# A change to a kernel

A Trainium2 kernel in raw Bass. Each change is traced through the code before it is run; then its result is given, and at the end why.

## The inputs

From the reference program:

~~~python
kernel_name = 'mk_gps_d2_gnn_r16_2b2e33'
~~~

The reference program's inputs, by name, type and shape:

~~~text
x: float32 [3125, 256]
src: int32 [100000]
dst: int32 [100000]
edge_attr_64: float32 [100000, 64]
L0_gnn_Wq: float32 [256, 256]
L0_gnn_Wk: float32 [256, 256]
L0_gnn_Wv: float32 [256, 256]
L0_gnn_W1: float32 [64, 256]
L0_gnn_b1: float32 [256]
L0_gnn_W2: float32 [256, 8]
L0_gnn_b2: float32 [8]
L0_gnn_Wo: float32 [256, 256]
L0_gnn_bo: float32 [256]
L0_mix_w_qkv: float32 [256, 768]
L0_mix_b_qkv: float32 [768]
L0_mix_kln_g: float32 [32]
L0_mix_kln_b: float32 [32]
L0_mix_vln_g: float32 [32]
L0_mix_vln_b: float32 [32]
L0_mix_w1: float32 [256, 256]
L0_mix_b1: float32 [256]
L0_mix_w2: float32 [256, 256]
L0_mix_b2: float32 [256]
L0_ffn_gate_w: float32 [256, 8]
L0_ffn_gate_b: float32 [8]
L0_ffn_w1: float32 [8, 256, 1024]
L0_ffn_b1: float32 [8, 1024]
L0_ffn_w2: float32 [8, 1024, 256]
L0_ffn_b2: float32 [8, 256]
L1_gnn_W1: float32 [256, 256]
L1_gnn_W2: float32 [256, 256]
L1_gnn_b: float32 [256]
L1_mix_Wqkv: float32 [768, 256]
L1_mix_ln1_g: float32 [256]
L1_mix_ln1_b: float32 [256]
L1_mix_W1: float32 [256, 256]
L1_mix_b1: float32 [256]
L1_mix_W2: float32 [256, 256]
L1_mix_b2: float32 [256]
L1_mix_ln2_g: float32 [256]
L1_mix_ln2_b: float32 [256]
L1_ffn_attention_mask: float32 [8, 1, 1, 256]
L1_ffn_wr: float32 [256, 1]
L1_ffn_br: float32 [1]
L1_ffn_w1: float32 [256, 1024]
L1_ffn_b1: float32 [1024]
L1_ffn_w2: float32 [1024, 256]
L1_ffn_b2: float32 [256]
~~~

## The kernel

This version passes the check below. Parts that the changes do not touch are left out, as marked.

~~~python
from contextlib import ExitStack
import concourse.bass as bass
from concourse import mybir
F32 = mybir.dt.float32
BF16 = mybir.dt.bfloat16
F32R = mybir.dt.float32r
I32 = mybir.dt.int32
U16 = mybir.dt.uint16
ALU = mybir.AluOpType
ACT = mybir.ActivationFunctionType
AX_X = mybir.AxisListType.X
N, E, D, H, FE = 3125, 100000, 256, 8, 64
HD = D // H
P = 128
RT = 125
# ... lines 16 to 27 left out
KC = D // P
RW = D + H
PP, PK = 98, 8
# ... lines 31 to 49 left out
EXPERTS, FF = 8, 1024
CAP = -(-5 * N // (4 * EXPERTS))
CAPR = 500
FC = FF // P
# ... lines 54 to 58 left out
class Kept:
    def __init__(self, kept):
        self.kept = kept
def stage(nc, s):
    ctx = ExitStack()
    def sb(name, shape, dt=F32):
        return ctx.enter_context(nc.sbuf_tensor(f"{s}_{name}", shape, dt))
    def ps(name, cols=512):
        return ctx.enter_context(nc.psum_tensor(f"{s}_{name}", [P, cols], F32))
    used = []
    def sem(name, kept=None):
        if kept is not None:
            return kept.enter_context(nc.semaphore(f"{s}_{name}"))
        used.append(ctx.enter_context(nc.semaphore(f"{s}_{name}")))
        return used[-1]
# ... lines 74 to 85 left out
def prepare(nc, K, I):
    ctx, sb, ps, sem = stage(nc, "prep")
    with ctx:
# ... lines 89 to 107 left out
        count = sb("count", [PP, PK])
# ... lines 109 to 152 left out
        cut = sem("cut")
        found_in = [sem(f"found_in{g}", kept=K.kept) for g in range(NG)]
# ... lines 155 to 158 left out
        def _(sp):
            sp.dma_start(dst_i[:], I["dst"].rearrange(e3, p=PP)).then_inc(dst_in, 16)
            for a, b in ((1, PP - 1), (PP - 1, PP)):
                sp.dma_start(prev_i[a:b, :], I["dst"][a * W - 1:b * W - 1].rearrange(e3, p=b - a)).then_inc(dst_in, 16)
            sp.dma_start(prev_i[0:1, 1:W], I["dst"][0:W - 1].rearrange(e3, p=1)).then_inc(dst_in, 16)
# ... lines 164 to 178 left out
            sp.dma_start(K.src_t[:, 0:ET], I["src"]).then_inc(src_in, 16)
# ... lines 180 to 187 left out
        def _(act):
            act.wait_ge(zeroed, 1)
            act.wait_ge(dst_in, 64)
            act.dma_start(K.qc_d.rearrange("(i p) d -> p i d", p=P),
                          zero[:].unsqueeze(1).to_broadcast([P, QR // P, 3 * D])).then_inc(zero_out, 16)
# ... lines 193 to 368 left out
def load_chunks(sp, dst, src, done):
    sp.dma_start(dst, src.rearrange("(c p) n -> p c n", p=P)).then_inc(done, 16)
def load_cols(sp, dst, src, done):
    for c in range(src.shape[0] // P):
        sp.dma_start(dst[:, c:c + 1], src[c * P:(c + 1) * P].rearrange("(p o) -> p o", o=1)).then_inc(done, 16)
def slot_tiles(i, u):
    return i - (u > 0)
class Norm:
    def __init__(self, K, sb, ps, sem):
        self.K = K
        self.eps = sb("ln_eps", [RT, 1])
        self.xn = [sb(f"ln_xn{u}", [RT, D]) for u in range(UN)]
        self.xt = [sb(f"ln_xt{u}", [P, KC, RT]) for u in range(UN)]
        self.stats = sb("ln_stats", [RT, NT, 6])
        self.mv = sb("ln_mv", [RT, NT, 2])
        self.dev = sb("ln_dev", [RT, NT])
        self.rdev = sb("ln_rdev", [RT, NT])
        self.psT = [ps(f"ln_psT{b}") for b in range(2)]
        self.eps_set = sem("ln_eps_set")
        self.step = sem("ln_step")
        self.dev_ready = sem("ln_dev_ready")
        self.xn_ready = sem("ln_xn_ready")
        self.turned = sem("ln_turned")
        self.xt_ready = sem("ln_xt_ready")
    def dve_deviations(self, dve):
        dve.memset(self.eps[:], EPS).then_inc(self.eps_set, 1)
        with dve.Fori(0, NG) as g:
            for u in range(UN):
                i = g * UN + u
                dve.bn_stats(self.stats[:, bass.ds(i, 1), :].rearrange("p o s -> p (o s)"),
                             self.K.x[:, bass.ds(i, 1), :].rearrange("p o d -> p (o d)")).then_inc(self.step, 1)
# ... lines 400 to 448 left out
def node_tables(nc, K, I):
    ctx, sb, ps, sem = stage(nc, "tab")
    with ctx:
# ... lines 452 to 482 left out
        w_in = sem("w_in")
# ... lines 484 to 496 left out
        q_out = [sem(f"q_out{u}", kept=K.kept) for u in range(UN)]
# ... lines 498 to 512 left out
        def _(sp):
# ... lines 514 to 530 left out
            def store(g, again):
                for u in range(UN):
                    i = g * UN + u
                    sp.wait_ge(kv_taken, i + 1)
                    sp.dma_start(K.kv_d[bass.ds(i * RT, RT), :], kvrow[RING[u]][:]).then_inc(kv_out[RING[u]], 16)
# ... lines 536 to 545 left out
        def _(pool):
# ... lines 547 to 559 left out
            pool.tensor_tensor(bres[:].rearrange("p (h d) -> p h d", d=HD), bias.rearrange("p (h d) -> p h d", d=HD),
                               bmean[:].unsqueeze(2).to_broadcast([1, 2 * H, HD]), ALU.subtract).then_inc(bias_cut, 1)
# ... lines 562 to 572 left out
            def affine(g, i, u, again):
# ... lines 574 to 576 left out
                for t in range(2):
                    pool.tensor_tensor(sca[:, t * H:(t + 1) * H, :], nrm[RING[u]][:, t * H:(t + 1) * H, :],
                                       gam[:, t:t + 1, :].to_broadcast([RT, H, HD]), ALU.mult).then_inc(sca_ready, 1)
# ... lines 580 to 582 left out
                for t in range(2):
                    pool.tensor_tensor(kvn[RING[u]][:, t * D:(t + 1) * D].rearrange("p (h d) -> p h d", h=H),
                                       sca[:, t * H:(t + 1) * H, :],
                                       bet[:, t:t + 1, :].to_broadcast([RT, H, HD]), ALU.add).then_inc(kvn_ready, 1)
# ... lines 587 to 594 left out
        def _(dve):
# ... lines 596 to 605 left out
            def invert(g, i, u, again):
# ... lines 607 to 611 left out
                dve.tensor_tensor(nrm[RING[u]][:], psM[RING[u]][0:RT, :].rearrange("p (h d) -> p h d", d=HD),
                                  hrdev[:].unsqueeze(2).to_broadcast([RT, 2 * H, HD]), ALU.mult).then_inc(nrm_ready, 1)
# ... lines 614 to 626 left out
            def lowest(g, i, u, again):
                if again:
                    dve.wait_ge(q_out[u], 16 * g)
                dve.tensor_copy(qidx[u][:], K.place[:, bass.ds(i, 1)]).then_inc(q_placed, 1)
# ... lines 631 to 722 left out
def edge_attention(nc, K, I):
    ctx, sb, ps, sem = stage(nc, "edge")
    with ctx:
        SW = 7 * H
        NW = 2
        w1 = sb("w1", [P, D])
# ... lines 729 to 731 left out
        b2 = sb("b2", [P, 1])
# ... lines 733 to 762 left out
        both = sb("both", [RT, D])
# ... lines 764 to 773 left out
        rows_in = [[sem(f"rows_in{p}{q}", kept=K.kept) for q in range(NQ)] for p in range(2)]
# ... lines 775 to 816 left out
        def _(sp):
            def load_windows(X, s):
# ... lines 819 to 821 left out
                for t in range(QT):
                    sp.dma_start(qw[:, s, t, :], K.qc_d[bass.ds(at[t], P), :], cond=at[1] < NARROW).then_inc(qw_in[s], 16)
# ... lines 824 to 833 left out
            for half in range(2):
                sp.dma_start(w1[half * FE:(half + 1) * FE, :], I["L0_gnn_W1"]).then_inc(w1_in, 16)
# ... lines 836 to 900 left out
        def _(pool):
# ... lines 902 to 904 left out
            def add_biases(it):
                if isinstance(it, int) and it == 0:
                    pool.wait_ge(obias_in, 32)
                    pool.tensor_tensor(both[:], obias[:, 0, :], obias[:, 1, :], ALU.add).then_inc(both_ready, 1)
                    pool.wait_ge(both_ready, 1)
                xi = K.x[:, bass.ds(it, 1), :].rearrange("p o d -> p (o d)")
                pool.tensor_tensor(xi, xi, both[:], ALU.add).then_inc(biased, 1)
# ... lines 912 to 930 left out
        def _(dve):
            def indices(G, p):
                dve.tensor_copy(idx[p][:], K.src_t[:, bass.ds(G * GT, GT)]).then_inc(idx_ready, 1)
            def slot_marks(X, s, g):
# ... lines 935 to 937 left out
                dve.tensor_tensor(slots[s % 2][:], sgb[h][:, (s % 2) * QT * EW:(s % 2 + 1) * QT * EW],
                                  K.rowb[:].to_broadcast([P, QT * EW]), ALU.is_equal).then_inc(slots_ready, 1)
# ... lines 940 to 961 left out
            def less_max(G):
                dve.wait_ge(gmx_ready, G + 1)
                dve.tensor_tensor(st[:], st[:], gmx[:], ALU.subtract).then_inc(dif_ready, 1)
                dve.tensor_copy(K.mfirst[:, bass.ds(G, 1)], gmx[:, 0:1]).then_inc(max_kept, 1)
                dve.tensor_copy(K.mlast[:, bass.ds(G, 1)], fmx[:, EW - 1:EW]).then_inc(max_kept, 1)
            def mix_values(it):
                dve.wait_ge(mix_mm, 4 * it + 2)
                dve.tensor_tensor(mr[:], ps_m[:, 0:KC * RT].rearrange("p (c n) -> p c n", c=KC),
                                  K.xt[:, :, bass.ds(it * RT, RT)], ALU.add).then_inc(mix_dve, 1)
# ... lines 971 to 992 left out
            def turn(it):
                for p in group_parts(it):
                    G = 2 * it + p
                    more = there(G + 1, EG)
                    for q in range(NQ):
# ... lines 998 to 1008 left out
                        dve.tensor_tensor(vals[q % 2][:, :, 0:D].rearrange("e t (h d) -> e t h d", h=H),
                                          kv[p][:, q * QT:(q + 1) * QT, D:2 * D].rearrange("e t (h d) -> e t h d", h=H),
                                          exg[:, q * QT * H:(q + 1) * QT * H].rearrange("e (t h) -> e t h", t=QT)
                                          .unsqueeze(3).to_broadcast([EW, QT, H, HD]), ALU.mult).then_inc(vals_ready, 1)
# ... lines 1013 to 1033 left out
        def _(act):
            act.wait_ge(w1_in, W1_IN)
            def hidden(G, half, k):
# ... lines 1037 to 1039 left out
                act.activation(hid[:, c, :, par, :], ps_h[n % 2][:].rearrange("p (b e) -> p b e", b=4),
                               ACT.Relu, bias=b1[:, c:c + 1]).then_inc(hid_ready, 1)
            def scores(G):
                act.wait_ge(st_done, G + 1)
                wait(act, ex_ready, G)
                act.activation(st[:], ps_s[:, 0:EW], ACT.Identity, bias=b2[:]).then_inc(st_ready, 1)
# ... lines 1046 to 1121 left out
        def _(pe):
            pe.wait_ge(w1_in, W1_IN)
            def hidden(G, half, k):
# ... lines 1125 to 1129 left out
                pe.matmul(ps_h[n % 2][:], w1[par * FE:(par + 1) * FE, c * P:(c + 1) * P],
# ... lines 1131 to 1162 left out
            def mix_query(it):
# ... lines 1164 to 1166 left out
                for co in range(KC):
                    for c in range(KC):
                        m = pe.matmul(ps_m[:, co * RT:(co + 1) * RT], mwq[:, c, co * P:(co + 1) * P],
                                      K.xt[:, c, bass.ds(it * RT, RT)], start=c == 0, stop=c == KC - 1)
# ... lines 1171 to 1248 left out
def join_attention(nc, K, I):
    ctx, sb, ps, sem = stage(nc, "join")
    with ctx:
# ... lines 1252 to 1288 left out
        kept = sem("kept")
# ... lines 1290 to 1300 left out
        bidx_in = sem("bidx_in", kept=K.kept)
        base_in = sem("base_in", kept=K.kept)
# ... lines 1303 to 1308 left out
        base_out = sem("base_out", kept=K.kept)
        row_in = [sem(f"row_in{g}", kept=K.kept) for g in range(NG)]
# ... lines 1311 to 1316 left out
        block = ctx.enter_context(nc.Block())
        @block.sync
        def _(sp):
            sp.dma_start(K.mfirst_d, K.mfirst[:]).then_inc(kept, 16)
            sp.dma_start(K.mlast_d, K.mlast[:]).then_inc(kept, 16)
# ... lines 1322 to 1325 left out
            sp.wait_ge(kept, 32)
            for dst, src in ((first, K.mfirst_d), (last, K.mlast_d)):
                sp.dma_start(dst[:].rearrange("h (t g) -> h t g", t=GT), src.rearrange("(t h) g -> h t g", h=H)).then_inc(t_in, 16)
# ... lines 1329 to 1358 left out
        def _(dve):
# ... lines 1360 to 1416 left out
            for k in range(EK):
                dve.tensor_tensor(rhs[:, k, 0:D].rearrange("p (h d) -> p h d", h=H),
                                  edge0[:, k, 0:D].rearrange("p (h d) -> p h d", h=H),
                                  K.join[:, k, 0:H].unsqueeze(2).to_broadcast([EP, H, HD]), ALU.mult).then_inc(rhs_ready, 1)
# ... lines 1421 to 1425 left out
            for k in range(EK):
                dve.wait_ge(joined, k + 1)
                J = psS[k % 3][0:EP, :]
                dve.tensor_tensor(base[:, k, 0:D].rearrange("p (h d) -> p h d", h=H),
                                  base[:, k, 0:D].rearrange("p (h d) -> p h d", h=H),
                                  J[:, RW:JW].unsqueeze(2).to_broadcast([EP, H, HD]), ALU.mult).then_inc(scaled, 1)
# ... lines 1432 to 1434 left out
            def mean(i):
# ... lines 1436 to 1444 left out
                dve.scalar_tensor_tensor(out=outn[b][:].rearrange("p (h d) -> p h d", h=H),
                                         in0=row[:, i, 0:D].rearrange("p (h d) -> p h d", h=H), scalar=K.has[:, i:i + 1],
                                         in1=rden[b][:].unsqueeze(2).to_broadcast([RT, H, HD]),
# ... lines 1448 to 1471 left out
        def _(pe):
# ... lines 1473 to 1498 left out
                    pe.wait_ge(x_ready, i - 1)
                for c in range(KC):
                    m = pe.matmul(psO[i % 2][0:RT, 0:D], outt[i % 2][:, c, :], wo[:, c, :], start=c == 0, stop=c == KC - 1)
                m.then_inc(out_done, 1)
            pe.wait_ge(wo_in, 16)
            for i in range(NT + 1):
                if i < NT:
# ... lines 1506 to 1512 stand in the diff
        gb = sb("gb", [RT, EXPERTS])
        zero = sb("zero", [RT, 4, D])
        xall = sb("xall", [RT, NT, D])
        eps = sb("eps", [RT, 1])
        stats = sb("stats", [RT, NT, 6])
        mv = sb("mv", [RT, NT, 2])
        dev = sb("dev", [RT, NT])
        rdev = sb("rdev", [RT, NT])
        xt = [sb(f"xt{u}", [P, KC, RT]) for u in range(UN)]
        TE = [RT, NT, EXPERTS]
        logit = sb("logit", TE)
        power = sb("power", TE)
        GE = [RT, UN, EXPERTS]
# ... lines 1526 to 1529 left out
        EG_ = [RT, EXPERTS, UN]
# ... lines 1531 to 1535 left out
        base = sb("base", [RT, EXPERTS])
# ... lines 1537 to 1540 left out
        kept = sb("kept", [RT, NT])
# ... lines 1542 to 1548 left out
        w_in = sem("w_in")
# ... lines 1550 to 1566 left out
        placed = sem("placed", kept=K.kept)
        block = ctx.enter_context(nc.Block())
        flat = "p e i -> p (e i)"
        W = EXPERTS * UN
        @block.sync
        def _(sp):
            load_chunks(sp, gw[:], I["L0_ffn_gate_w"], w_in)
            sp.dma_start(gb[:], bcast_row(I["L0_ffn_gate_b"], RT)).then_inc(w_in, 16)
# ... lines 1575 to 1580 stand in the diff
            pool.iota(eid_i[:], [[0, UN], [1, EXPERTS]], base=-EXPERTS, channel_multiplier=0).then_inc(consts, 1)
            pool.memset(keep[:], 1.0).then_inc(consts, 1)
            pool.memset(base[:], 0.0).then_inc(consts, 1)
            pool.wait_ge(consts, 4)
            pool.memset(keep[:, :, 0:1], 0.0).then_inc(consts, 1)
            pool.wait_ge(zeroed, 16 * EXPERTS)
            for g in range(NG):
                pool.wait_ge(routed, g + 1)
                pool.nop(nofuse=True)
                for i in range(g * UN, (g + 1) * UN):
                    pool.indirect_dma_start(K.ebuf_d, bass.IndirectOffsetOnAxis(ap=place[:, i:i + 1], axis=0), xall[:, i, :], None,
                                            bounds_check=EXPERTS * CAPR - 1, oob_is_err=False).then_inc(placed, 16)
            pool.wait_ge(placed, 16 * NT)
        @block.vector
        def _(dve):
# ... lines 1596 to 1617 left out
            def keep_logits(g):
                for i in range(g * UN, (g + 1) * UN):
                    dve.wait_ge(l_done, i + 1)
                    dve.tensor_tensor(logit[:, i, :], psL[i % 2][0:RT, 0:EXPERTS], gb[:], ALU.add).then_inc(l_ready, 1)
            def route(g):
# ... lines 1623 to 1626 left out
                then(dve.tensor_tensor(lg, lg, big[:, own].unsqueeze(2).to_broadcast(GE), ALU.subtract))
# ... lines 1628 to 1630 left out
                dve.tensor_tensor(hote[:].rearrange("p e i -> p i e"), eid[:], best[:, own].unsqueeze(2).to_broadcast(GE),
                                  ALU.is_equal).then_inc(chosen, 1)
                also(dve.tensor_scalar(expert[:, own], best[:, own], float(EXPERTS), float(CAPR), ALU.add, ALU.mult))
# ... lines 1634 to 1638 left out
                then(dve.tensor_tensor(run[:], run[:], base[:].unsqueeze(2).to_broadcast(EG_), ALU.add))
# ... lines 1640 to 1645 left out
                also(dve.tensor_scalar(kept[:, own], pos[:, own], float(CAP), None, ALU.is_lt))
# ... lines 1647 to 1649 left out
                then(dve.scalar_tensor_tensor(out=slot[:, own], in0=kept[:, own], scalar=-float(EXPERTS * CAPR), in1=slot[:, own],
                                              op0=ALU.mult, op1=ALU.add))
                dve.tensor_scalar(place[:, own], slot[:, own], float(EXPERTS * CAPR), None, ALU.add).then_inc(routed, 1)
# ... lines 1653 to 1670 left out
            then(dve.tensor_tensor(K.prob[:], K.prob[:], kept[:], ALU.mult))
# ... lines 1672 to 1692 left out
        def _(pe):
# ... lines 1694 to 1701 left out
            def logits(i):
# ... lines 1703 to 1705 left out
                for c in range(KC):
                    m = pe.matmul(psL[i % 2][0:RT, 0:EXPERTS], xt[i % UN][:, c, :], gw[:, c, :], start=c == 0, stop=c == KC - 1)
                m.then_inc(l_done, 1)
            def count(g):
# ... lines 1710 to 1714 left out
            for i in range(NT):
# ... lines 1716 to 1718 left out
                if i % UN == 1 and i > UN:
                    count(i // UN - 1)
            count(NG - 1)
class Items:
    def __init__(self, K, I, sb, sem):
        self.K, self.I = K, I
        W = PK * EW
        self.ri = sb("it_ri", [PP, W], I32)
        self.sg = sb("it_sg", [PP, W], BF16)
        self.ends = sb("it_ends", [P, ET])
        self.pick = sb("it_pick", [PP, PK, PW], BF16)
        self.src = sb("it_src", [PP, W])
        self.u = sb("it_u", [P, IB, EW])
        self.hi = sb("it_hi", [PP, W])
        self.number = sb("it_number", [P, IB])
        self.down = sb("it_down", [P, IB])
        self.tile = sb("it_tile", [P, IB])
        self.tile_i = sb("it_tile_i", [P, IB], I32)
        self.junk = sb("it_junk", [P, ET], BF16)
        self.off = sb("it_off", [P, IB])
        self.row_v = sb("it_row_v", [P, IB])
        self.bad = sb("it_bad", [P, IB, EW])
        self.loaded = sem("it_loaded")
        self.step = sem("it_step")
        self.counted = sem("it_counted")
        self.picked = sem("it_picked")
        self.kept = sem("it_kept", kept=K.kept)
        self.rows_in = sem("it_rows_in", kept=K.kept)
        self.coded = sem("it_coded")
    def sp_loads(self, sp):
        K, e3 = self.K, "(p k) -> p k"
# ... lines 1750 to 1753 left out
    def dve_rows(self, dve):
        K = self.K
# ... lines 1756 to 1766 left out
        hi, src = self.hi[:], self.src[:]
        then(dve.tensor_copy(src, self.ri[:]))
        then(dve.tensor_scalar(hi, src, -float(RT // 2), 1.0 / RT, ALU.add, ALU.mult))
# ... lines 1770 to 1773 left out
        also(dve.scalar_tensor_tensor(out=self.pick[:, :, 2 * EW:PW], in0=hi.rearrange(k3, j=EW), scalar=-float(RT),
                                      in1=src.rearrange(k3, j=EW), op0=ALU.mult, op1=ALU.add))
# ... lines 1776 to 1792 left out
    def pool_codes(self, pool):
        K = self.K
        pool.wait_ge(self.step, 8)
        pool.dma_start(K.pick_d.rearrange("(p k) w -> p k w", p=PP), self.pick[:]).then_inc(self.kept, 16)
# ... lines 1797 to 1801 left out
        pool.wait_ge(self.kept, 16)
# ... lines 1803 to 1809 left out
        pool.tensor_tensor(self.u[:], K.pk[:, :, 0:EW], self.off[:].unsqueeze(2).to_broadcast([P, IB, EW]),
                           ALU.add).then_inc(self.coded, 1)
        pool.wait_ge(self.coded, 2)
        pool.tensor_tensor(self.bad[:], self.u[:], self.u[:], ALU.mult).then_inc(self.coded, 1)
        pool.wait_ge(self.coded, 3)
        pool.tensor_scalar(self.bad[:], self.bad[:], 1.5, FAR, ALU.is_gt, ALU.mult).then_inc(self.coded, 1)
        pool.tensor_tensor(self.u[:], self.u[:], K.pk[:, :, EW:2 * EW], ALU.add).then_inc(self.coded, 1)
# ... lines 1817 to 1822 stand in the diff
        self.K = K
        self.lo = [sb(f"deg_lo{b}", [EW, self.CT, RT], BF16) for b in range(2)]
        self.hi = [sb(f"deg_hi{b}", [EW, self.CT, self.HW], BF16) for b in range(2)]
        self.part = sb("deg_part", [P, RT])
        self.pick = sb("deg_pick", [P, NT])
        self.folded = sem("deg_folded")
        self.parted = sem("deg_parted")
        self.ps = ps("deg_ps")
        self.marked = sem("deg_marked")
        self.counted = sem("deg_counted")
    def dve_marks(self, dve, e, k, p, static):
        c = e * self.CH + k
        b = (p * self.CH + k) % 2
        tiles = bass.ds(c * self.CT, self.CT)
        if not static or c >= 2:
            dve.wait_ge(self.counted, c - 1)
        for marks, digit, n in ((self.lo, self.K.src_lo, RT), (self.hi, self.K.src_hi, self.HW)):
            dve.tensor_tensor(marks[b][:], self.K.colb[:, 0:n].unsqueeze(1).to_broadcast([EW, self.CT, n]),
                              digit[:, tiles].unsqueeze(2).to_broadcast([EW, self.CT, n]), ALU.is_equal
                              ).then_inc(self.marked, 1)
    def pe_count(self, pe, e, k, p, static):
# ... lines 1844 to 1846 left out
        for j in range(self.CT):
            q = j % 4
            m = pe.matmul(self.ps[self.HW * q:self.HW * (q + 1), 0:RT], self.hi[b][:, j, :], self.lo[b][:, j, :],
                          start=static and c == 0 and j < 4,
                          stop=static and c == EXPERTS * self.CH - 1 and j >= self.CT - 4, skip_group_check=True)
        m.then_inc(self.counted, 1)
    def dve_keep(self, dve):
# ... lines 1854 to 1859 left out
        dve.wait_ge(self.counted, EXPERTS * self.CH)
# ... lines 1861 to 1867 left out
class Final:
    def __init__(self, K, tiles, rt, out, sb, sem):
        self.K, self.tiles, self.rt, self.out = K, tiles, rt, out
        self.row = K.xrow[0:rt, 0:tiles, :]
        self.own = K.xt[0:rt].rearrange("p c n -> p (c n)")[:, 0:tiles * (D + 2)].rearrange("p (t d) -> p t d", d=D + 2)
        self.node = sb("end_node", [rt, tiles], I32)
        self.kept = sem("end_kept")
        self.sorted = sem("end_sorted", kept=K.kept)
        self.own_in = sem("end_own_in")
        self.node_ready = sem("end_node_ready")
        self.row_ready = sem("end_row_ready")
        self.row_out = sem("end_row_out", kept=K.kept)
    def sp_rows(self, sp):
        for g in range(NG):
            sp.dma_start(self.out[g * UN * RT:(g + 1) * UN * RT, :].rearrange("(t p) d -> p t d", p=RT),
                         self.K.xw[:, g * UN:(g + 1) * UN, 0:D]).then_inc(self.kept, 16)
        sp.wait_ge(self.sorted, 16 * NT)
        sp.dma_start(self.own, self.K.sel_d.rearrange("(t p) d -> p t d", p=self.rt)).then_inc(self.own_in, 16)
    def pool_rows(self, pool):
# ... lines 1887 to 1890 left out
        pool.wait_ge(self.kept, 16 * NG)
# ... lines 1892 to 1898 left out
    def dve_row(self, dve, Y, y, bias, y_ready):
        dve.tensor_tensor(self.row[:, Y, :], y, bias[:, 0:D], ALU.add).then_inc(y_ready, 1)
        first = self.tiles - 2 * UT
        if Y < first:
            return
        if Y == first:
            dve.wait_ge(self.own_in, 16)
            dve.tensor_copy(self.node[:], self.own[:, :, D + 1]).then_inc(self.node_ready, 1)
        n = Y - first
        for Z in range(3 * n, 3 * n + 3) if n < UT else (Y,):
# ... lines 1909 to 1915 stand in the diff
    shared = not callable(weights)
# ... lines 1917 to 1927 stand in the diff
        y = [sb(f"y{b}", [rt, D]) for b in range(2)]
        b1u = sb("b1u", [P, FC])
# ... lines 1930 to 1937 stand in the diff
        rows_in = [sem(f"rows_in{b}") for b in range(2)]
        turned = sem("turned")
        rowt_ready = sem("rowt_ready")
        hid_done = sem("hid_done")
        hid_ready = sem("hid_ready")
        y_done = sem("y_done")
        y_ready = sem("y_ready")
        y_out = [sem(f"y_out{b}") for b in range(2)]
        end = Final(K, units * MT, rt, dst, sb, sem) if final else None
        degrees = Degrees(K, sb, ps, sem) if count else None
        items = Items(K, I, sb, sem) if count else None
        block = ctx.enter_context(nc.Block())
        def w_slot(p):
            return 0 if shared else p
        def pairs(eng, turn):
            last = units // 2 - 1
            turn(0, False, True)
            if last > 1:
                with eng.Fori(1, last) as it:
                    turn(it, True, True)
            turn(last, True, False)
        @block.sync
        def _(sp):
# ... lines 1961 to 1975 stand in the diff
            if final:
                end.sp_rows(sp)
            def turn(it, more):
                for p in range(2):
                    e = it * 2 + p
                    if more:
                        sp.wait_ge(turned, KC * (e + 1))
                        load_rows(e + 2, p)
                    for t in range(0 if final else MT):
                        Y = e * MT + t
                        sp.wait_ge(y_ready, Y + 1)
                        sp.dma_start(dst[bass.ds(Y * rt, rt), :], y[t % 2][:]).then_inc(y_out[t % 2], 16)
                    if more and not shared:
                        load_weights(e + 2, p)
            with sp.Fori(0, units // 2 - 1) as it:
                turn(it, True)
            turn(units // 2 - 1, False)
            for b in range(0 if final else 2):
                sp.wait_ge(y_out[b], 16 * units * MT // 2)
        @block.gpsimd
        def _(pool):
            if count:
                items.pool_codes(pool)
            if final:
                end.pool_rows(pool)
        @block.tensor
        def _(pe):
            pe.wait_ge(b_in, 32)
            pe.transpose(psT[0][:, 0:nb * FC], b1r[:], K.ident[0:nb * FC, 0:nb * FC]).then_inc(b1_turned, 1)
            pe.wait_ge(b1_ready, 1)
            def turn_rows(e, p, it, first):
                pe.wait_ge(rows_in[p], 16 * (it + 1))
                for c in range(KC):
                    if not first:
                        pe.wait_ge(rowt_ready, KC * (e - 1) + c + 1)
                    for t in range(MT):
                        m = pe.transpose(psT[c][:, t * rt:(t + 1) * rt], rows[p][:, t, c * P:(c + 1) * P], K.ident[0:rt, 0:rt])
                    m.then_inc(turned, 1)
            def turn(it, again, more):
                if not again:
                    turn_rows(0, 0, 0, True)
                for p in range(2):
                    e = it * 2 + p
                    pe.wait_ge(w_in[w_slot(p)], 32 if shared else 32 * (it + 1))
                    pe.wait_ge(rowt_ready, KC * (e + 1))
                    for f in range(FC):
                        if again or p or f >= 2:
                            pe.wait_ge(hid_ready, FC * e + f - 1)
                        for c in range(KC):
                            m = pe.matmul(psH[f % 2][:, 0:UR], w1[w_slot(p)][:, c, f * P:(f + 1) * P], rowt[p][:, c, :],
                                          start=c == 0, stop=c == KC - 1)
                        m.then_inc(hid_done, 1)
                        if count and f in (2, 4, 5, 7):
# ... lines 2029 to 2031 left out
                    pe.wait_ge(hid_ready, FC * (e + 1))
                    for t in range(MT):
                        if again or p or t >= 2:
                            pe.wait_ge(y_ready, MT * e + t - 1)
                        for f in range(FC):
                            m = pe.matmul(psY[t % 2][0:rt, 0:D], hid[:, f, t * rt:(t + 1) * rt], w2[w_slot(p)][:, f, :],
                                          start=f == 0, stop=f == FC - 1)
                        m.then_inc(y_done, 1)
                        if count and t:
                            degrees.pe_count(pe, e, 3 + t, p, isinstance(e, int))
            pairs(pe, turn)
            if count:
                degrees.pe_fold(pe)
        @block.scalar
        def _(act):
            def turn(it, again, more):
                for p in range(2):
                    e = it * 2 + p
                    act.wait_ge(bu_ready, e + 1)
                    for f in range(FC):
                        act.wait_ge(hid_done, FC * e + f + 1)
# ... lines 2053 to 2055 left out
        def _(dve):
            dve.wait_ge(b1_turned, 1)
            dve.tensor_copy(b1[:], psT[0][:, 0:nb * FC]).then_inc(b1_ready, 1)
            dve.wait_ge(b1_ready, 1)
            def keep_turned(e, p, again):
                for c in range(KC):
                    dve.wait_ge(turned, KC * e + c + 1)
                    if again:
                        dve.wait_ge(hid_done, FC * (e - 1))
                    dve.tensor_copy(rowt[p][:, c, :], psT[c][:, 0:UR]).then_inc(rowt_ready, 1)
            def turn(it, again, more):
                if not again:
                    keep_turned(0, 0, False)
                for p in range(2):
                    e = it * 2 + p
                    if again or p:
                        dve.wait_ge(hid_ready, FC * e)
                        dve.wait_ge(y_done, MT * e)
                    eb = 0 if shared else e
                    dve.tensor_copy(b1u[:], b1[:, bass.ds(eb * FC, FC)]).then_inc(bu_ready, 1)
                    if count:
# ... lines 2077 to 2085 left out
                    for t in range(MT):
                        Y = e * MT + t
                        if count and t < 3:
                            degrees.dve_marks(dve, e, 4 + t, p, isinstance(e, int))
                        dve.wait_ge(y_done, Y + 1)
                        if final:
                            end.dve_row(dve, Y, psY[t % 2][0:rt, 0:D], b2, y_ready)
# ... lines 2093 to 2095 left out
                        dve.tensor_tensor(y[t % 2][:], psY[t % 2][0:rt, 0:D], b2[:, bass.ds(eb * D, D)], ALU.add
                                          ).then_inc(y_ready, 1)
                    if count and not again:
                        items.dve_tiles(dve, 2 * p, 3)
            pairs(dve, turn)
            if count:
                degrees.dve_keep(dve)
def message_tables(nc, K, I):
    ctx, sb, ps, sem = stage(nc, "mtab")
    with ctx:
# ... lines 2106 to 2129 left out
        w_in = sem("w_in")
        row_in = [sem(f"row_in{u}", kept=K.kept) for u in range(UN)]
# ... lines 2132 to 2160 left out
        block = ctx.enter_context(nc.Block())
# ... lines 2162 to 2173 left out
        def _(pool):
            def gather(i):
# ... lines 2176 to 2178 left out
                pool.indirect_dma_start(row[i % UN][:], None, K.ey_d, bass.IndirectOffsetOnAxis(ap=K.slot[:, i:i + 1], axis=0)
# ... lines 2180 to 2199 left out
            for s in range(STEPS):
                for part, lag in ((second, NORM + 1), (third, NORM + 2)):
                    if tile_of(s, lag) is not None:
                        part(s - lag)
                i = tile_of(s, CLEAN - UN + 1)
                if i is not None and i >= UN:
                    gather(i)
        @block.vector
        def _(dve):
# ... lines 2209 to 2254 left out
            for s in range(STEPS):
                n = tile_of(s, NORM)
                if n is not None and n % UN == 0:
                    inverse(n // UN)
                for part, lag in ((normalise, NORM), (finite, CLEAN), (values, VALUES), (limit, CLEAN), (aggregate, MOMENTS), (merge, CLEAN),
                                  (keys, KEYS), (add, CLEAN), (measure, CLEAN)):
                    if tile_of(s, lag) is not None:
# ... lines 2262 to 2272 left out
        def _(act):
# ... lines 2274 to 2308 left out
            for s in range(STEPS):
                n = tile_of(s, NORM)
                if n is not None and n % UN == 0:
                    deviation(n // UN)
                for part, lag in ((scale, CLEAN), (keep_turned, NORM), (first, NORM), (values, VALUES), (second, NORM + 2),
                                  (exponential, VALUES)):
                    if tile_of(s, lag) is not None:
                        part(s - lag)
        @block.tensor
        def _(pe):
# ... lines 2319 to 2349 left out
            for s in range(STEPS + 1):
                for part, lag in ((accumulate, SUM), (turn, NORM), (key_value, KV)):
                    if tile_of(s, lag) is not None:
                        part(s - lag)
def edge_messages(nc, K, I):
    ctx, sb, ps, sem = stage(nc, "msg")
    with ctx:
# ... lines 2357 to 2365 left out
        b2 = sb("b2", [RT, D])
# ... lines 2367 to 2387 left out
        w_in = sem("w_in")
# ... lines 2389 to 2440 left out
        def _(sp):
# ... lines 2442 to 2444 left out
            sp.dma_start(b2[:], bcast_row(I["L1_mix_b2"], RT)).then_inc(w_in, 16)
            def turn(it):
                for gl in range(GL):
                    g = it * GL + gl
                    sp.wait_ge(row_ready, g + 1)
                    sp.dma_start(K.part1_d[bass.ds(g * GR, GR), :], rows[gl % 3][:].bitcast(I32)).then_inc(rows_out[gl % 3], 16)
# ... lines 2451 to 2454 left out
        def _(pe):
# ... lines 2456 to 2464 left out
            def count(g, gl, b):
# ... lines 2466 to 2538 left out
        def _(pool):
            pool.wait_ge(w_in, W_IN)
            def add_bias(it, what, j, later):
                T = it * UN + j - later
                if what == "hidden":
                    pool.wait_ge(x1_turned, T + 1)
                    pool.tensor_tensor(x1[held(j - later)][:], x1[held(j - later)][:], b2[:], ALU.add).then_inc(residual, 1)
# ... lines 2546 to 2608 left out
        def _(dve):
            dve.memset(eps[:], EPS).then_inc(w_in, 1)
            dve.tensor_copy(twice[:], K.colb[:, 0:RT].unsqueeze(2).to_broadcast([EW, RT, 2])).then_inc(twice_ready, 1)
# ... lines 2612 to 2618 left out
            def marks(g, j):
# ... lines 2620 to 2622 left out
                for out, width, digit in ((lom[j], RT, lo_t), (com[j], IC, code_t)):
                    dve.tensor_tensor(out[:], twice[:, 0:width, :].unsqueeze(1).to_broadcast([EW, n2, width, 2]),
                                      digit[:, bass.ds(g * GI + i0, 2 * n2)].rearrange("e (k j) -> e k j", j=2).unsqueeze(2)
                                      .to_broadcast([EW, n2, width, 2]), ALU.is_equal).then_inc(marked, 1)
# ... lines 2627 to 2629 left out
            def mix(it, what, j, later):
# ... lines 2631 to 2671 left out
                if what == "norm2":
# ... lines 2673 to 2678 left out
                    xo = K.x[:, bass.ds(T, 1), :].rearrange("p o d -> p (o d)")
# ... lines 2680 to 2695 left out
def join_messages(nc, K, I):
    ctx, sb, ps, sem = stage(nc, "mjoin")
    with ctx:
        w1 = sb("w1", [P, KC, D])
        w2 = sb("w2", [P, KC, D])
# ... lines 2701 to 2722 left out
        w_in = sem("w_in")
# ... lines 2724 to 2728 left out
        edge_in = sem("edge_in", kept=K.kept)
        base_in = sem("base_in", kept=K.kept)
        joined = sem("joined")
        base_ready = sem("base_ready")
        base_out = sem("base_out", kept=K.kept)
        row_in = [sem(f"row_in{g}", kept=K.kept) for g in range(NG)]
# ... lines 2735 to 2745 left out
        block = ctx.enter_context(nc.Block())
        @block.sync
        def _(sp):
            sp.dma_start(drow[:], bcast_row(K.dfirst_d, EP)).then_inc(drow_in, 16)
            load_chunks(sp, w1[:], I["L1_gnn_W1"], w_in)
            load_chunks(sp, w2[:], I["L1_gnn_W2"], w_in)
# ... lines 2752 to 2860 left out
        def _(pe):
# ... lines 2862 to 2881 left out
            def products(i):
# ... lines 2883 to 2886 left out
                for k, w in enumerate((w1, w2)):
# ... lines 2888 to 2897 left out
def route_topk(nc, K, I):
    ctx, sb, ps, sem = stage(nc, "topk")
    with ctx:
# ... lines 2901 to 2939 left out
        w_in = sem("w_in")
# ... lines 2941 to 2955 left out
        placed = sem("placed", kept=K.kept)
        block = ctx.enter_context(nc.Block())
# ... lines 2958 to 2986 left out
        def _(dve):
# ... lines 2988 to 3000 left out
            def weigh(g):
# ... lines 3002 to 3004 left out
                dve.tensor_tensor(prod[g % 2][:], xall[:, g * UN:(g + 1) * UN, :], wr[:].unsqueeze(1).to_broadcast([RT, UN, D]),
# ... lines 3006 to 3034 left out
            then(dve.tensor_tensor(flip[:], flip[:], under[:].unsqueeze(2).to_broadcast([RT, NT, 2]), ALU.mult))
            then(dve.tensor_tensor(key[:], half[:], flip[:], ALU.add))
            rounds = 0
            for w, value in enumerate((key[:, :, 1], low[:])):
                for size in DIGITS:
                    then(dve.tensor_scalar(thr[:], K.col[0:RT, 1:LV + 1], float(size), base[w][:, 0:1], ALU.mult, ALU.add))
                    dve.tensor_tensor(over[:], value.unsqueeze(1).to_broadcast([RT, LV, NT]),
                                      thr[:].unsqueeze(2).to_broadcast([RT, LV, NT]), ALU.is_ge).then_inc(tallied, 1)
# ... lines 3043 to 3076 left out
        @block.tensor
        def _(pe):
            pe.wait_ge(consts, 3)
            for r in range(2 * len(DIGITS)):
                pe.wait_ge(tallied, r + 1)
                pe.matmul(psC[0:RT, 0:LV * NT], onesb[:], over[:].rearrange("p l i -> p (l i)"), start=True, stop=True).then_inc(counted, 1)
            pe.wait_ge(picked, 2)
            flat = sel[:].rearrange("p w i -> p (w i)")
# ... lines 3085 to 3095 stand in the diff
        def sb(name, shape, dt=F32):
            return ctx.enter_context(nc.sbuf_tensor(f"all_{name}", shape, dt))
        def dram(name, shape, dt=F32):
            return nc.dram_tensor(f"scratch_{name}", shape, dt).ap()
        K = Kept(ctx)
        K.x = sb("x", [RT, NT, D])
        K.ident = sb("ident", [P, P])
        K.tri = sb("tri", [P, P])
        K.ones = sb("ones", [P, P])
        K.col = sb("col", [P, P])
        K.colb = sb("colb", [P, P], BF16)
        K.row_i = sb("row_i", [P, 1], I32)
        K.rowf = sb("rowf", [P, 1])
        K.rowb = sb("rowb", [P, 1], BF16)
        K.identb = sb("identb", [P, P], BF16)
        K.deg = sb("deg", [RT, NT])
        K.mfirst = sb("mfirst", [P, EG])
        K.mlast = sb("mlast", [P, EG])
        K.part_d = dram("part", [ET * P, RW], I32)
        K.has = sb("has", [RT, NT])
        K.rdeg = sb("rdeg", [RT, NT])
        K.join = sb("join", [EP, EK, 2 * H + 1])
        K.tilebase = sb("tilebase", [P, NT])
        K.prob = sb("prob", [RT, NT])
        K.slot = sb("slot", [RT, NT], I32)
        K.ebuf_d = dram("ebuf", [EXPERTS * CAPR, D])
        K.ey_d = dram("ey", [EXPERTS * CAPR, D])
        K.part1_d = dram("part1", [UN * GL * GR, D], I32)
        K.pick_d = dram("pick", [ET, PW], BF16)
        K.v_d = dram("v", [ET])
        K.ends_d = dram("ends", [ET])
        K.row0_d = dram("row0", [ET])
        K.startp = sb("startp", [RT, NT, 2], I32)
        K.far = sb("far", [1, 2], I32)
        K.bidx = sb("bidx", [EP, EK, 2], I32)
        K.start_d = dram("start", [N + 1, 2], I32)
        K.tbuf_d = dram("tbuf", [UT * TU * TKR, D])
        K.sel_d = dram("sel", [UT * TU * TKR, D + 2])
        K.mks = sb("mks", [P, KC, H])
        K.weight = sb("weight", [RT, NT])
        K.mfirst_d = dram("mfirst", [P, EG])
        K.mlast_d = dram("mlast", [P, EG])
        K.src_hi, K.src_lo = (sb(n, [EW, ET], BF16) for n in ("shi", "slo"))
        K.dfirst = sb("dfirst", [EP, EK])
        K.xt = sb("xt", [P, KC, N])
        K.mkv = sb("mkv", [P, KC, P])
        K.kv_d = dram("kv", [N + 1, 2 * D])
        K.qc_d = dram("qc", [QR, 3 * D], BF16)
        K.tile_d = dram("tile", [ET, TW])
        K.seg_d = dram("seg", [ET * EW], BF16)
        K.neg_d = dram("neg", [ET, EW + 1])
        K.cont_d = dram("cont", [ET])
        K.dfirst_d = dram("dfirst", [ET])
        K.code_d = dram("code", [ET])
        K.single_d = dram("single", [ET])
        with ExitStack() as first_layer:
            def sb0(name, shape, dt=F32):
                return first_layer.enter_context(nc.sbuf_tensor(f"first_{name}", shape, dt))
# ... lines 3154 to 3161 left out
        K.pk = sb("pk", [P, IB, PW], BF16)
        K.row0 = sb("row0", [EP, EK])
        K.e0 = sb("e0", [EP, EK], I32)
        layer0_experts(nc, K, I)
        K.wqkv_t = sb("wqkv_t", [P, KC, 3 * D])
        K.w1_t = sb("w1_t", [P, KC, D])
        K.w2_t = sb("w2_t", [P, KC, D])
        K.xrow = sb("xrow", [RT, NT, D])
        K.fp = sb("fp", [RT, NT, 3, D], BF16)
# ... lines 3171 to 3173 left out
        K.xw = K.fp[:].rearrange("p i t d -> p i (t d)").bitcast(F32)[:, :, 0:D + 2]
        route_topk(nc, K, I)
        networks(nc, K, I, "ffn1", TU, TKR, (I["L1_ffn_w1"], I["L1_ffn_w2"]),
                 I["L1_ffn_b1"].rearrange("(c p) -> c p", p=P), I["L1_ffn_b2"].rearrange("(o d) -> o d", o=1),
                 ACT.Gelu_apprx_tanh, K.tbuf_d, out, final=True)
_OUT = ((N, D), "float32")
_INS = ["x", "src", "src_row", "dst", "edge_t", "L0_gnn_Wq", "L0_gnn_Wk", "L0_gnn_Wv", "L0_gnn_W1", "L0_gnn_b1", "L0_gnn_W2",
        "L0_gnn_b2", "L0_gnn_Wo", "L0_gnn_bo", "L0_mix_w_qkv", "L0_mix_b_qkv", "L0_mix_kln_g", "L0_mix_kln_b",
        "L0_mix_vln_g", "L0_mix_vln_b", "L0_mix_w1", "L0_mix_b1", "L0_mix_w2", "L0_mix_b2", "L0_ffn_gate_w",
        "L0_ffn_gate_b", "L0_ffn_w1", "L0_ffn_b1", "L0_ffn_w2", "L0_ffn_b2", "L1_gnn_W1", "L1_gnn_W2", "L1_gnn_b",
        "L1_mix_Wqkv_t", "L1_mix_ln1_g", "L1_mix_ln1_b", "L1_mix_W1_t", "L1_mix_b1", "L1_mix_W2_t", "L1_mix_b2",
        "L1_mix_ln2_g", "L1_mix_ln2_b", "L1_ffn_wr", "L1_ffn_br", "L1_ffn_w1", "L1_ffn_b1", "L1_ffn_w2", "L1_ffn_b2"]
def kernel(**inputs):
# ... lines 3187 to 3192 left out
    src = _np.append(_np.asarray(inputs["src"]), _np.full(pad, N, _np.int32)).astype(_np.int32)
    dst = _np.append(_np.asarray(inputs["dst"]), _np.full(pad, N, _np.int32)).astype(_np.int32)
    edge = _np.append(_np.asarray(inputs["edge_attr_64"]), _np.zeros((pad, FE), _np.float32), axis=0)
    edge = edge.reshape(EG, 4, 2, 2, EW, FE).transpose(0, 3, 5, 2, 1, 4).reshape(EG, P, 8 * EW)
    inputs = {**inputs, "src": src.reshape(ET, EW).T, "src_row": src, "dst": dst, "edge_t": edge,
              **{f"{n}_t": _np.asarray(inputs[n]).T for n in ("L1_mix_Wqkv", "L1_mix_W1", "L1_mix_W2")}}
    arrays, args = {}, {}
    for name in _INS:
        a = _np.ascontiguousarray(inputs[name])
        arrays[f"in_{name}_dram"] = a
        args[name] = nc.dram_tensor(f"in_{name}_dram", a.shape, _mybir.dt.from_np(a.dtype), kind="ExternalInput").ap()
    shape, dtype = _OUT
    out = nc.dram_tensor("out_0_dram", shape, _mybir.dt.from_np(_np.dtype(dtype)), kind="ExternalOutput").ap()
# ... lines 3206 to 3208 left out
~~~

## The check

Each version is built for the chip and then run in the instruction-level simulator with its race detector on. The run must end, and the outputs must be finite and agree with the reference within bounds. A version can fail by a data race, a semaphore race, a deadlock, NaN or inf, wrong values, a read of memory that it has not written, or a refusal by the build. The simulator fills memory that was never written with NaN and refuses most reads of bytes that still belong to an earlier tile.

## Change 1, to the kernel above

~~~diff
--- before.py
+++ after.py
@@ -1506,7 +1506,7 @@
                     turn(i)
                 if i >= 1:
                     product(i - 1)
-def route_experts(nc, K, I):
+def route_experts(nc, K, I, A, weights, bias1, bias2):
     ctx, sb, ps, sem = stage(nc, "route")
     with ctx:
         gw = sb("gw", [P, KC, EXPERTS])
@@ -1575,6 +1575,9 @@
             sp.wait_ge(consts, 1)
             for e in range(EXPERTS):
                 sp.dma_start(K.ebuf_d[e * CAPR:(e + 1) * CAPR, :].rearrange("(t p) d -> p t d", p=RT), zero[:]).then_inc(zeroed, 16)
+            A.sp_biases(sp, bias1, bias2)
+            for e in range(2):
+                A.sp_weights(sp, e, weights(e))
         @block.gpsimd
         def _(pool):
             pool.memset(zero[:], 0.0).then_inc(consts, 1)
@@ -1817,6 +1820,21 @@
         pool.wait_ge(self.coded, 5)
         pool.tensor_tensor(K.pk[:, :, 0:EW], self.u[:], self.bad[:], ALU.add).then_inc(self.coded, 1)
         pool.wait_ge(self.coded, 6)
+class Ahead:
+    def __init__(self, K, s, sb, sem, nw, nb, rt):
+        self.w1 = [sb(f"{s}_w1{b}", [P, KC, FF]) for b in range(nw)]
+        self.w2 = [sb(f"{s}_w2{b}", [P, FC, D]) for b in range(nw)]
+        self.b1r = sb(f"{s}_b1r", [nb * FC, P])
+        self.b2 = sb(f"{s}_b2", [rt, nb * D])
+        self.w_in = [sem(f"w_in{b}") for b in range(nw)]
+        self.b_in = sem("b_in")
+    def sp_weights(self, sp, b, pair):
+        m1, m2 = pair
+        sp.dma_start(self.w1[b][:], m1.rearrange("(c p) f -> p c f", p=P)).then_inc(self.w_in[b], 16)
+        sp.dma_start(self.w2[b][:], m2.rearrange("(c p) d -> p c d", p=P)).then_inc(self.w_in[b], 16)
+    def sp_biases(self, sp, bias1, bias2):
+        sp.dma_start(self.b1r[:], bias1).then_inc(self.b_in, 16)
+        sp.dma_start(self.b2[:], bias2.to_broadcast(list(self.b2[:].shape))).then_inc(self.b_in, 16)
 class Degrees:
     CH, CT, HW = 7, 14, 32
     def __init__(self, K, sb, ps, sem):
@@ -1909,7 +1927,7 @@
             dve.wait_ge(y_ready, Z + 1)
             dve.scalar_tensor_tensor(out=self.row[:, Z, :], in0=self.row[:, Z, :], scalar=self.own[:, Z, D:D + 1],
                                      in1=self.own[:, Z, 0:D], op0=ALU.mult, op1=ALU.add).then_inc(self.row_ready, 1)
-def networks(nc, K, I, s, units, rt, weights, bias1, bias2, func, src, dst, count=False, final=False):
+def networks(nc, K, I, s, units, rt, weights, bias1, bias2, func, src, dst, count=False, final=False, ahead=None):
     ctx, sb, ps, sem = stage(nc, s)
     MT = UT
     UR = MT * rt
@@ -1917,11 +1935,9 @@
     nb = 1 if shared else units
     with ctx:
         nw = 1 if shared else 2
-        w1 = [sb(f"w1{b}", [P, KC, FF]) for b in range(nw)]
-        w2 = [sb(f"w2{b}", [P, FC, D]) for b in range(nw)]
-        b1r = sb("b1r", [nb * FC, P])
+        A = ahead if ahead is not None else Ahead(K, s, sb, sem, nw, nb, rt)
+        w1, w2, b1r, b2, w_in, b_in = A.w1, A.w2, A.b1r, A.b2, A.w_in, A.b_in
         b1 = sb("b1", [P, nb * FC])
-        b2 = sb("b2", [rt, nb * D])
         rows = [sb(f"rows{b}", [rt, MT, D]) for b in range(2)]
         rowt = [sb(f"rowt{b}", [P, KC, UR]) for b in range(2)]
         hid = sb("hid", [P, FC, UR])
@@ -1930,8 +1946,6 @@
         psT = [ps(f"psT{b}") for b in range(KC)]
         psH = [ps(f"psH{b}") for b in range(2)]
         psY = [ps(f"psY{b}") for b in range(2)]
-        w_in = [sem(f"w_in{b}") for b in range(nw)]
-        b_in = sem("b_in")
         b1_turned = sem("b1_turned")
         b1_ready = sem("b1_ready")
         bu_ready = sem("bu_ready")
@@ -1961,15 +1975,16 @@
             def load_rows(e, p):
                 sp.dma_start(rows[p][:], src[bass.ds(e * UR, UR), :].rearrange("(t p) d -> p t d", p=rt)).then_inc(rows_in[p], 16)
             def load_weights(e, p):
-                m1, m2 = weights if shared else weights(e)
-                sp.dma_start(w1[p][:], m1.rearrange("(c p) f -> p c f", p=P)).then_inc(w_in[p], 16)
-                sp.dma_start(w2[p][:], m2.rearrange("(c p) d -> p c d", p=P)).then_inc(w_in[p], 16)
-            sp.dma_start(b1r[:], bias1).then_inc(b_in, 16)
-            sp.dma_start(b2[:], bias2.to_broadcast([rt, nb * D])).then_inc(b_in, 16)
-            load_rows(0, 0)
-            load_weights(0, 0)
-            load_rows(1, 1)
-            if not shared:
+                A.sp_weights(sp, p, weights if shared else weights(e))
+            if ahead is None:
+                A.sp_biases(sp, bias1, bias2)
+            if not final:
+                load_rows(0, 0)
+            if ahead is None:
+                load_weights(0, 0)
+            if not final:
+                load_rows(1, 1)
+            if ahead is None and not shared:
                 load_weights(1, 1)
             if count:
                 items.sp_loads(sp)
@@ -3085,11 +3100,13 @@
             pe.matmul(psB[0:RT, 0:2 * NT], K.ones[0:RT, 0:RT], flat, start=True, stop=True).then_inc(ranked, 1)
             pe.matmul(psA[0:RT, 0:2 * NT], K.tri[0:RT, 0:RT], flat, start=True, stop=True).then_inc(ranked, 1)
 def layer0_experts(nc, K, I):
-    route_experts(nc, K, I)
-    networks(nc, K, I, "ffn0", EXPERTS, RT,
-             lambda e: tuple(I[w][bass.ds(e, 1)].rearrange("o a b -> (o a) b") for w in ("L0_ffn_w1", "L0_ffn_w2")),
-             I["L0_ffn_b1"].rearrange("e (c p) -> (e c) p", p=P), I["L0_ffn_b2"].rearrange("(o e) d -> o (e d)", o=1),
-             ACT.Relu, K.ebuf_d, K.ey_d, count=True)
+    weights = lambda e: tuple(I[w][bass.ds(e, 1)].rearrange("o a b -> (o a) b") for w in ("L0_ffn_w1", "L0_ffn_w2"))
+    bias1, bias2 = I["L0_ffn_b1"].rearrange("e (c p) -> (e c) p", p=P), I["L0_ffn_b2"].rearrange("(o e) d -> o (e d)", o=1)
+    with ExitStack() as both:
+        A = Ahead(K, "net0", lambda n, shape, dt=F32: both.enter_context(nc.sbuf_tensor(n, shape, dt)),
+                  lambda n: K.kept.enter_context(nc.semaphore(f"net0_{n}")), 2, EXPERTS, RT)
+        route_experts(nc, K, I, A, weights, bias1, bias2)
+        networks(nc, K, I, "ffn0", EXPERTS, RT, weights, bias1, bias2, ACT.Relu, K.ebuf_d, K.ey_d, count=True, ahead=A)
 def program(nc, I, out):
     ctx = ExitStack()
     with ctx:
~~~

### Trace

1. Hunks in order.
- `route_experts` takes `A, weights, bias1, bias2`.
- Its SP block, after the eight `zeroed` DMAs, adds `A.sp_biases` and `A.sp_weights(sp, e, weights(e))` for e = 0, 1.
- New class `Ahead` holds `w1`, `w2`, `b1r`, `b2`, `w_in`, `b_in` and two SP helpers.
- `networks` gets `ahead=None`. It takes those buffers and semaphores from `A` and drops its own.
- The SP prologue of `networks` changes. Biases and weights are issued only when `ahead is None`. `load_rows(0, 0)` and `load_rows(1, 1)` are issued only under `if not final:`.
- `layer0_experts` builds one `Ahead` on stack `both`, with semaphores entered on `K.kept`, and passes it to both stages.

2. Buffers. Does the early weight load have the shapes that `networks` reads? `Ahead(K, "net0", ..., 2, EXPERTS, RT)` gives `w1` [128, 2, 1024] twice, `w2` [128, 8, 256] twice, `b1r` [64, 128] and `b2` [125, 2048]. In the first call `shared` is false because `weights` is callable, so nw = 2 and nb = 8. These match the removed declarations. `bias1` rearranged is (8*8, 128) = (64, 128), which matches `b1r`. `bias2` is (1, 2048), broadcast to 125 rows. These are plain fp32 copies on SP. Closed.

3. Space. Per partition the pre-allocation costs 4 × 8192 + 512 + 8192 = 41472 bytes. In `networks` these bytes were already allocated, so that stage does not grow. In `route_experts` they are new, beside `xall` at 25 × 256 × 4 = 25600, `zero` at 4096, `xt` at 1000 per copy, and small routing tables of at most 800 bytes each. The `networks` stage carries `hid` 12000, `rows` 6144, `rowt` 6000, `y` 2048 and the `Items` and `Degrees` tiles beside the same weights. The total of `route_experts` does not look larger than that of `networks`. The full total cannot be formed because lines are left out, but no sign of an overflow appears.

4. Lifetime. Are the weights overwritten between the route stage and `networks`? The stack `both` is opened before `route_experts` enters its own context and closes after `networks` returns. Stage tiles are therefore allocated beside `A`, not over it. Closed by `with ExitStack() as both:` enclosing both calls.

5. Semaphores of the first call. In the route stage SP issues two DMAs per slot, giving `w_in[0]` = 32 and `w_in[1]` = 32, and `b_in` = 32. In `networks`, PE waits `b_in >= 32` and `w_in[w_slot(p)] >= 32 * (it + 1)`.
- it = 0 needs 32, supplied early.
- it = 1 needs 64. It is supplied by `load_weights(e + 2, p)` in `turn(0, True)`, issued after `y_ready` has reached the last tile of e, so PE has finished reading that slot.
- it = 3 (last) needs 128. SP's Fori runs it = 0, 1, 2, so 32 + 3 × 32 = 128.

Two DMAs share one semaphore, but only the full sum of both is waited on. The Trainium skill, "DMA: Bandwidth & Descriptors", says an intermediate value proves nothing and the full count proves that the data landed; here each wait is for the full count. Closed.

6. Does a stage end clear these semaphores while the DMAs are in flight? `sem` appends to `used` only when `kept` is None. The new lambda enters `K.kept` directly and never appends to `used`. The in-flight increments are therefore not among the semaphores in that list. The clearing lines themselves are left out.

7. Rows of the first call. `final` is False, so `if not final:` issues `load_rows(0, 0)` and `load_rows(1, 1)` as before. `rows_in[0]` and `rows_in[1]` each get 16, and further turns add 16 each. `K.ebuf_d` is filled in the route stage and the pool ends that stage with `pool.wait_ge(placed, 16 * NT)`. Closed.

8. The second call: `networks(nc, K, I, "ffn1", TU, TKR, (w1, w2), ..., K.tbuf_d, out, final=True)` with `ahead` None. `shared` is true, so nw = 1 and nb = 1. `Ahead` is built from the stage's own `sb` and `sem`, so its semaphores carry the stage prefix and are in `used`. `A.sp_biases` gives `b_in` = 32. `load_weights(0, 0)` gives `w_in[0]` = 32, which matches the shared wait of 32. Closed for weights.

9. Rows of the second call. Who loads units 0 and 1? Both prologue calls are under `if not final:`, so with `final=True` neither is issued. Next on SP is `if final: end.sp_rows(sp)`. Its printed body is the `K.xw` stores into `out`, the wait on `sorted`, and one load into `self.own` on `own_in`. No line there touches `rows` or `rows_in`. `Final(K, units * MT, rt, dst, sb, sem)` receives neither `rows` nor `rows_in`, and `load_rows` is local to the SP function. The left-out lines of `pool_rows` therefore have no name for them either.

10. SP then enters `turn(0, True)`. For p = 0, e = 0 it runs `sp.wait_ge(turned, KC * (e + 1))`, with KC = 2, so `turned >= 2`, before `load_rows(2, 0)`. `turned` is raised in `turn_rows`.

11. PE: `b_in >= 32` passes, and the `b1r` transpose and `b1_ready` proceed. `pairs` calls `turn(0, False, True)`, which calls `turn_rows(0, 0, 0, True)`. Its first line is `pe.wait_ge(rows_in[p], 16 * (it + 1))`, that is `rows_in[0] >= 16`. The count is 0. The only increment of `rows_in` is in `load_rows`, and the first remaining such call stands behind `turned >= 2`. PE waits for SP and SP waits for PE.

12. Could some TU avoid the cycle? Even without the SP Fori, the last turn has `more` False and loads nothing, so `rows_in[0]` still stays 0. The DVE waits `turned >= 1` in `keep_turned(0, 0, False)` and ACT waits on `hid_done`. Neither can release PE. The hang holds on every schedule.

13. Weighing. The early load for layer 0 closes on its counts, shapes and lifetimes. The moved conditions in `networks` remove the two first row loads of the final stage and put nothing in their place. Nothing earlier in the program shows a certain fault, and no read of the unfilled `rows` can happen because PE stops before it. The forecast is a deadlock in the `ffn1` stage, with PE on `rows_in[0] >= 16` and SP on `turned >= 2`.

Verdict before the run: it deadlocks (chance of passing: 3 in 100).

### Result

The version deadlocked.

~~~text
DeadlockException: Deadlock detected!
simulate(): machine quiescent with 30 timeline(s) still parked — deadlock:
  core 0 I-22692: parked on SemWait { wait: SyncWait { sync_type: semaphore, id: 157, ant_name: Some("ffn1_turned"), wait_mode: sem_ge_imm, wait_value: Some(2), wait_reg: None }, receive_overhead_ns: 0 }
  core 0 I-22777: parked on SemWait { wait: SyncWait { sync_type: semaphore, id: 106, ant_name: Some("ffn1_end_node_ready"), wait_mode: sem_ge_imm, wait_value: Some(1), wait_reg: None }, receive_overhead_ns: 8 }
  core 0 I-22863: parked on SemWait { wait: SyncWait { sync_type: semaphore, id: 155, ant_name: Some("ffn1_rows_in0"), wait_mode: sem_ge_imm, wait_value: Some(16), wait_reg: None }, receive_overhead_ns: 29 }
  core 0 I-23155: parked on SemWait { wait: SyncWait { sync_type: semaphore, id: 154, ant_name: Some("ffn1_bu_ready"), wait_mode: sem_ge_imm, wait_value: Some(1), wait_reg: None }, receive_overhead_ns: 4 }
[cut]
~~~

## Trying a fix

Steps 9 to 11 found this fault. The message parks `ffn1_rows_in0` at 16 and `ffn1_turned` at 2, the pair of step 11. The repair must supply both first row loads with `final=True`, so both `if not final:` guards go; the early weight load stays.

~~~diff
--- before.py
+++ after.py
@@ -1979,10 +1979,8 @@
             if ahead is None:
                 A.sp_biases(sp, bias1, bias2)
-            if not final:
-                load_rows(0, 0)
+            load_rows(0, 0)
             if ahead is None:
                 load_weights(0, 0)
-            if not final:
-                load_rows(1, 1)
+            load_rows(1, 1)
             if ahead is None and not shared:
                 load_weights(1, 1)
~~~

Each `rows_in` semaphore gets its first 16 before SP waits for `turned`, so PE can start, and later turns add 16 each as in the passing version. For `ffn1` the SP prologue has its original order again: biases, rows, weights, rows. No tile or semaphore is added. The remaining risk is a fault in the second network that the deadlock hid; its buffers and counts equal the old ones, so that risk is small. Chance of passing: 94 in 100.

The patched version passed the check.

The run confirms that `ffn1` now completes and that the early weight load of layer 0 passes with it; the patched version was not run on a chip. The patch cures the fault, adds no order beyond the original prologue, and gives up only the two `if not final:` guards. The run shows only that the two restored loads pass together. The forecast's "gets its first 16 before SP waits for `turned`" is inexact: the loads are issued before that wait and may land during it.

## Why change 1 failed

The rule comes from the code: a wait needs an increment that does not depend on that wait. The same waits stand in the passing kernel, where the unconditional `load_rows(0, 0)` and `load_rows(1, 1)` of the prologue fed them. A chip would hang too, since the counts are fixed by the program; the Trainium skill, "Debugging Trainium Hangs", names unsatisfiable semaphore waits as a cause.

The trace in hindsight. The forecast was right. Step 11 decided it, on the missing loads found in step 9.

Step 3 is false: "`hid` 12000, `rows` 6144, `rowt` 6000". The index `3 + t` must end at CH - 1 = 6, and `CAPR` = 500 rows per unit make four tiles of 125, so MT = 4 and UR = 500. So `hid` is 16000, `rows` 8192 and `rowt` 8000 bytes.

Step 12 is false: "ACT waits on `hid_done`". ACT first waits `bu_ready >= e + 1`, and the message shows it parked there at 1.

Steps 3 and 6 rested partly on left-out lines. The pass of the patched version settles that space did not refuse the build and that the early load of layer 0 is sound under the check.

To carry over. When a change puts prologue loads under a flag in a stage called twice, list for each call which line makes the first increment of every semaphore those loads fed, and check that it does not stand behind a wait that the consumer can meet only after that increment.
